# A change to a kernel

A Trainium2 kernel in Tile for eight cores. Each change is traced through the code before it is run; then its result is given, and at the end why.

## The inputs

From the reference program:

~~~python
kernel_name = 'mk_seq_preln_d1_jaxref_r4_785af5'
~~~

The reference program's inputs, by name, type and shape, before any split over the cores:

~~~text
L0_attn_x: bfloat16 [32, 512, 256]
L0_attn_Wq: bfloat16 [256, 256]
L0_attn_Wk: bfloat16 [256, 256]
L0_attn_Wv: bfloat16 [256, 256]
L0_attn_Wu: bfloat16 [256, 256]
L0_attn_bu: bfloat16 [256]
L0_ffn_W_r: bfloat16 [256, 256]
L0_ffn_W_k: bfloat16 [256, 256]
L0_ffn_W_v: bfloat16 [256, 256]
L0_ffn_mu_r: bfloat16 [256]
L0_ffn_mu_k: bfloat16 [256]
~~~

## The kernel

This version passes the check below.

~~~python
import numpy as np
from concourse import bass, mybir
BF = mybir.dt.bfloat16
F32 = mybir.dt.float32
ACT = mybir.ActivationFunctionType
ALU = mybir.AluOpType
NB = 4
T = 512
C = 256
NCORES = 8
def input_shard_spec():
    return {"L0_attn_x": (("core_a", "core_b", "hbm"), None, None)}
def _np_bf16(a):
    return a.astype(mybir.dt.np(BF))
def kernel(tc, ins, outs):
    nc = tc.nc
    x_d = ins["L0_attn_x"]
    out_d = outs[0]
    half = 128
    theta = (1.0 / 10000.0 ** (np.arange(half, dtype=np.float32) / np.float32(half))).astype(np.float32)
    ang = theta[:, None] * np.arange(T, dtype=np.float32)[None, :]
    cs_np = np.stack([np.cos(ang), np.sin(ang)], axis=1).astype(np.float32)
    cs_d = nc.inline_tensor(_np_bf16(cs_np.reshape(128, 2 * T)), name="rope_cs")
    id_d = nc.inline_tensor(_np_bf16(np.eye(128, dtype=np.float32)), name="ident")
    ET = mybir.EngineType
    from contextlib import ExitStack
    with ExitStack() as es:
        const = es.enter_context(tc.tile_pool(name="const", bufs=1))
        wk = es.enter_context(tc.tile_pool(name="wk", bufs=2))
        wkp = es.enter_context(tc.tile_pool(name="wkp", bufs=5))
        ps_s = es.enter_context(tc.tile_pool(name="ps_s", bufs=3, space=bass.MemoryType.PSUM))
        ps_av = es.enter_context(tc.tile_pool(name="ps_av", bufs=1, space=bass.MemoryType.PSUM))
        ps_m = es.enter_context(tc.tile_pool(name="ps_m", bufs=1, space=bass.MemoryType.PSUM))
        every = const.tile([128, 2 * NB, NCORES, 2 * C], BF, name="every")
        cc_ = es.enter_context(tc.collective(replica_groups=[list(range(8))], shared_outs=[every[:]], sems=2 * NB))
        es.enter_context(tc.manual_schedule(engines={ET.PE, ET.Activation, ET.DVE, ET.Pool, ET.SP}))
        def mt(shape, dt, name):
            return ps_m.tile(shape, dt, tag="m", name=name)
        def st_(shape, dt, name):
            return ps_s.tile(shape, dt, tag="s", name=name)
        xt = [const.tile([128, 4, C], BF, name=f"x{b}") for b in range(NB)]
        ident = const.tile([128, 128], BF, name="identb")
        cs = const.tile([128, 2, T], BF, name="cs")
        def load_x(b, t0, t1):
            nc.sync.dma_start(out=xt[b][:, t0:t1, :],
                              in_=x_d[b, 128 * t0:128 * t1].rearrange("(a p) c -> p a c", p=128))
        def load_w(name, perm, eng):
            w = const.tile([128, 2, C], BF, name="w_" + name)
            src = ins[name]
            pat = "(p a) c -> p a c" if perm else "(a p) c -> p a c"
            eng.dma_start(out=w[:], in_=src[:, :].rearrange(pat, a=2))
            return w
        load_x(0, 0, 2)
        w_q = load_w("L0_attn_Wq", True, nc.scalar)
        nc.scalar.dma_start(out=ident[:], in_=id_d[:, :])
        w_k = load_w("L0_attn_Wk", True, nc.scalar)
        load_x(0, 2, 4)
        nc.sync.dma_start(out=cs[:].rearrange("p a t -> p (a t)"), in_=cs_d[:, :])
        w_v = load_w("L0_attn_Wv", False, nc.sync)
        mhalf = const.tile([128, 4], F32, name="mhalf")
        nc.gpsimd.memset(mhalf[:], -0.5)
        qk = [const.tile([128, 4, 2, T], BF, name=f"qk{i}") for i in range(2)]
        va = [const.tile([128, 4, 16, 17], BF, name=f"va{i}") for i in range(2)]
        nc.vector.memset(qk[0][:].rearrange("p a b t -> p (a b t)").bitcast(F32), 0.0)
        nc.gpsimd.memset(va[0][:, :, :, 16:17], 1.0)
        late = {}
        def late_loads():
            for b in range(1, NB):
                load_x(b, 0, 4)
            late["w_u"] = load_w("L0_attn_Wu", False, nc.sync)
            late["wf_r"] = load_w("L0_ffn_W_r", False, nc.sync)
            late["wf_k"] = load_w("L0_ffn_W_k", False, nc.sync)
            late["wf_v"] = load_w("L0_ffn_W_v", False, nc.sync)
            mu = const.tile([128, 2, 2], F32, name="mu")
            nc.gpsimd.dma_start(out=mu[:, 0, :], in_=ins["L0_ffn_mu_r"][:].rearrange("(a p) -> p a", p=128))
            nc.gpsimd.dma_start(out=mu[:, 1, :], in_=ins["L0_ffn_mu_k"][:].rearrange("(a p) -> p a", p=128))
            bu = const.tile([128, C], F32, name="bu")
            nc.gpsimd.dma_start(out=bu[:], in_=ins["L0_attn_bu"][:].unsqueeze(0).broadcast_to([128, C]))
            omu = const.tile([128, 2, 2], F32, name="omu")
            nc.gpsimd.memset(qk[1][:].rearrange("p a b t -> p (a b t)").bitcast(F32), 0.0)
            nc.gpsimd.memset(va[1][:, :, :, 16:17], 1.0)
            nc.gpsimd.tensor_scalar(out=omu[:], in0=mu[:], scalar1=-1.0, scalar2=1.0, op0=ALU.mult, op1=ALU.add)
            late["mu"], late["bu"], late["omu"] = mu, bu, omu
        def transpose_w(w, p):
            for cc in range(2):
                for dd in range(2):
                    nc.tensor.transpose(p[:, cc, dd * 128:(dd + 1) * 128], w[:, dd, cc * 128:(cc + 1) * 128], ident[:])
        def wt_tile(name):
            return const.tile([128, 2, C], BF, name="wt_" + name)
        ffw = {}
        def ffn_u():
            p = mt([128, 2, C], BF, "pw")
            transpose_w(late["w_u"], p)
            ffw["u"] = wt_tile("u")
            nc.vector.tensor_copy(ffw["u"][:], p[:])
        def ffn_mu(key, i):
            p = mt([128, 2, C], BF, "pw")
            transpose_w(late["wf_" + key], p)
            a, bb = wt_tile(key + "a"), wt_tile(key + "b")
            for cc in range(2):
                nc.vector.tensor_scalar_mul(a[:, cc, :], p[:, cc, :], late["mu"][:, i, cc:cc + 1])
                nc.vector.tensor_scalar_mul(bb[:, cc, :], p[:, cc, :], late["omu"][:, i, cc:cc + 1])
            ffw[key + "a"], ffw[key + "b"] = a, bb
        def ffn_v():
            p = mt([128, 2, C], BF, "pw")
            transpose_w(late["wf_v"], p)
            ffw["v"] = wt_tile("v2")
            nc.vector.tensor_scalar_mul(ffw["v"][:], p[:], 0.5)
        def ln_stats(src, n):
            st = wk.tile([128, n, 6], F32, tag=f"st{n}", name="st")
            mv = wk.tile([128, n, 2], F32, tag=f"mv{n}", name="mv")
            rs = wk.tile([128, n], F32, tag=f"rs{n}", name="rs")
            for i in range(n):
                nc.vector.bn_stats(out=st[:, i, :], in_=src[:, i, :])
            for i in range(n):
                nc.vector.bn_aggr(out=mv[:, i, :], in_=st[:, i, :])
            nc.gpsimd.tensor_scalar(out=rs[:], in0=mv[:, :, 1], scalar1=1e-5, scalar2=None, op0=ALU.add)
            nc.gpsimd.tensor_tensor(out=rs[:], in0=rs[:], in1=mhalf[:, :n], op=ALU.pow)
            return mv, rs
        def ln_apply(src, n, out, mv, rs):
            for i in range(n):
                nc.vector.tensor_scalar(out=out[:, i, :], in0=src[:, i, :], scalar1=mv[:, i, 0:1],
                                        scalar2=rs[:, i:i + 1], op0=ALU.subtract, op1=ALU.mult)
        state = {}
        xnT = [None] * NB
        xb = [None] * NB
        def pre_stats(b):
            state["mv"] = ln_stats(xt[b], 4)
        def pre_apply(b):
            xn = wk.tile([128, 4, C], BF, tag="xn", name="xn")
            state["xn"] = xn
            ln_apply(xt[b], 4, xn, *state["mv"])
            pre_xb(b)
        def pre_xb(b):
            xb[b] = wk.tile([128, 4, C], F32, tag="xb", name="xb")
            for t in range(4):
                nc.gpsimd.tensor_tensor(out=xb[b][:, t, :], in0=xt[b][:, t, :], in1=late["bu"][:], op=ALU.add)
        def pre_xnT(b):
            xn = state["xn"]
            p = mt([128, 2, T], BF, "pxt")
            for cc in range(2):
                for t in range(4):
                    nc.tensor.transpose(p[:, cc, t * 128:(t + 1) * 128], xn[:, t, cc * 128:(cc + 1) * 128], ident[:])
            xnT[b] = wk.tile([128, 2, T], BF, tag="xnT", name="xnT")
            nc.vector.tensor_copy(xnT[b][:], p[:])
        def proj(b, w_i, e, p, t0, t1, tt, tt0):
            wt = (wt_q, wt_k)[w_i]
            wtv = wt[:].rearrange("p a (e d) -> p a e d", e=2)
            n = t1 - t0
            for cc in range(2):
                nc.tensor.matmul(p, lhsT=wtv[:, cc, e, :], rhs=xnT[b][:, cc, t0:t1], start=(cc == 0), stop=(cc == 1))
            nc.vector.tensor_tensor(out=tt[:, w_i, 2 * e:2 * e + 2, tt0:tt0 + n],
                                    in0=p.unsqueeze(1).broadcast_to([128, 2, n]), in1=cs[:, :, t0:t1], op=ALU.mult)
        def pre_proj(b, w_i, e):
            if w_i == 0 and e == 0:
                state["tt"] = wk.tile([128, 2, 4, T], BF, tag="ropet", name="ropet")
            p = mt([128, T], F32, "pqk")
            proj(b, w_i, e, p[:], 0, T, state["tt"], 0)
        def rope(b, eng, tt, t0, t1, tag):
            n = t1 - t0
            re = wk.tile([128, 2, n], BF, tag="re" + tag, name="re")
            im = wk.tile([128, 2, n], BF, tag="im" + tag, name="im")
            eng.tensor_tensor(out=re[:], in0=tt[:, :, 0, :], in1=tt[:, :, 3, :], op=ALU.subtract)
            eng.tensor_tensor(out=im[:], in0=tt[:, :, 1, :], in1=tt[:, :, 2, :], op=ALU.add)
            for g in range(4):
                nc.sync.dma_start(out=qk[b % 2][0:128:4, g, :, t0:t1], in_=re[32 * g:32 * g + 32, :, :])
                nc.sync.dma_start(out=qk[b % 2][1:128:4, g, :, t0:t1], in_=im[32 * g:32 * g + 32, :, :])
        def pre_v(b, tp, p=None, eng=None):
            if p is None:
                p = mt([128, 2, C], F32, "pv")
            for t in range(2):
                tok = (2 * tp + t) * 128
                for cc in range(2):
                    nc.tensor.matmul(p[:, t, :], lhsT=xnT[b][:, cc, tok:tok + 128], rhs=wt_v[:, cc, :],
                                     start=(cc == 0), stop=(cc == 1))
            if eng is None:
                nc.vector.tensor_copy(va[b % 2][:, 2 * tp:2 * tp + 2, :, 0:16],
                                      p[:].rearrange("p t (h d) -> p t h d", d=16))
            else:
                nc.scalar.copy(va[b % 2][:, 2 * tp:2 * tp + 2, :, 0:16],
                               p[:].rearrange("p t (h d) -> p t h d", d=16))
        x2T = [None] * NB
        def post_at(u):
            at = state[("attn", u)]
            p = mt([128, 2, 256], BF, "pat")
            for cc in range(2):
                for t in range(2):
                    nc.tensor.transpose(p[:, cc, t * 128:(t + 1) * 128], at[:, t, cc * 128:(cc + 1) * 128], ident[:])
            atT = wk.tile([128, 2, 256], BF, tag="atT", name="atT")
            nc.vector.tensor_copy(atT[:], p[:])
            state[("atT", u)] = atT
        def post_wu(u):
            b, qh = divmod(u, 2)
            atT = state[("atT", u)]
            p2 = mt([128, 2, C], F32, "pwu")
            for t in range(2):
                for cc in range(2):
                    nc.tensor.matmul(p2[:, t, :], lhsT=atT[:, cc, t * 128:(t + 1) * 128], rhs=ffw["u"][:, cc, :],
                                     start=(cc == 0), stop=(cc == 1))
            x1 = wk.tile([128, 2, C], F32, tag="x1", name="x1")
            nc.vector.tensor_tensor(out=x1[:], in0=p2[:], in1=xb[b][:, 2 * qh:2 * qh + 2, :], op=ALU.add)
            state[("x1", u)] = x1
            state["mv2"] = ln_stats(x1, 2)
        def post_apply(u):
            x2n = wk.tile([128, 2, C], BF, tag="x2n", name="x2n")
            ln_apply(state[("x1", u)], 2, x2n, *state["mv2"])
            state["x2n"] = x2n
        def post_x2T(u):
            b, qh = divmod(u, 2)
            x2n = state["x2n"]
            p = mt([128, 2, 256], BF, "px2")
            for cc in range(2):
                for t in range(2):
                    nc.tensor.transpose(p[:, cc, t * 128:(t + 1) * 128], x2n[:, t, cc * 128:(cc + 1) * 128], ident[:])
            if qh == 0:
                x2T[b] = wk.tile([128, 2, 2 + T], BF, tag="x2T", name="x2T")
                nc.vector.memset(x2T[b][:, :, 0:2], 0.0)
            nc.vector.tensor_copy(x2T[b][:, :, 2 + 256 * qh:2 + 256 * qh + 256], p[:])
        def post_k(u, eng=None):
            b, qh = divmod(u, 2)
            o = 2 + 256 * qh
            xx = x2T[b]
            p = mt([128, 2, 256], F32, "pk")
            for f in range(2):
                i = 0
                for w, sh in (("ka", 0), ("kb", 1)):
                    for cc in range(2):
                        nc.tensor.matmul(p[:, f, :], lhsT=ffw[w][:, cc, f * 128:(f + 1) * 128],
                                         rhs=xx[:, cc, o - sh:o - sh + 256], start=(i == 0), stop=(i == 3))
                        i += 1
            rk = wk.tile([128, 2, 256], BF, tag="rk", name="rk")
            nc.vector.tensor_scalar_max(rk[:], p[:], 0.0)
            ks = wk.tile([128, 2, 256], BF, tag="ks", name="ks")
            (eng or nc.gpsimd).tensor_tensor(out=ks[:], in0=rk[:], in1=rk[:], op=ALU.mult)
            state[("ks", u)] = ks
        def post_r(u):
            b, qh = divmod(u, 2)
            o = 2 + 256 * qh
            xx = x2T[b]
            p2 = mt([128, 2, C], F32, "pr")
            for t in range(2):
                i = 0
                for w, sh in (("ra", 0), ("rb", 1)):
                    for cc in range(2):
                        s = o + 128 * t - sh
                        nc.tensor.matmul(p2[:, t, :], lhsT=xx[:, cc, s:s + 128], rhs=ffw[w][:, cc, :],
                                         start=(i == 0), stop=(i == 3))
                        i += 1
            state["pr"] = p2
        def post_tanh(u):
            th = wk.tile([128, 2, C], F32, tag="th", name="th")
            nc.scalar.activation(th[:], state["pr"][:], ACT.Tanh, scale=0.5)
            state[("th", u)] = th
        def post_v2(u):
            b, qh = divmod(u, 2)
            ks, th, x1 = state[("ks", u)], state[("th", u)], state[("x1", u)]
            p = mt([128, 2, C], F32, "pv2")
            for t in range(2):
                for f in range(2):
                    nc.tensor.matmul(p[:, t, :], lhsT=ks[:, f, t * 128:(t + 1) * 128], rhs=ffw["v"][:, f, :],
                                     start=(f == 0), stop=(f == 1))
            o = wk.tile([128, 2, C], F32, tag="o", name="o")
            nc.vector.scalar_tensor_tensor(out=o[:], in0=th[:], scalar=1.0, in1=p[:], op0=ALU.add, op1=ALU.mult)
            y = wk.tile([128, 2 * C], BF, tag="y", name="y")
            nc.vector.tensor_tensor(out=y[:], in0=o[:].rearrange("p a c -> p (a c)"),
                                    in1=x1[:].rearrange("p a c -> p (a c)"), op=ALU.add)
            cc_.remote_dma_broadcast_einops(every[:, u], y[:], remote_sem=cc_.sems[u], repeat="R p f -> S p R f")
        def store(u):
            b, qh = divmod(u, 2)
            cc_.wait_inc(cc_.sems[u], 16, acquire=[every[:, u]])
            for t in range(2):
                o0 = qh * 256 + t * 128
                nc.sync.dma_start(
                    out=out_d[:, o0:o0 + 128, :].rearrange("(r b) p c -> b p r c", b=NB)[b],
                    in_=every[:, u, :, t * C:(t + 1) * C])
        NSLOT = 8 * 2 * NB
        order = [(g, kp) for g in range(4) for kp in range(2)]
        s_tiles = {}
        p_tiles = {}
        def emit_S(k):
            u, i = divmod(k, 8)
            b, qh = divmod(u, 2)
            g, kp = order[i]
            tl = [st_([128, 2, 2, 256], F32, "s") for _ in range(2)]
            for kl in range(2):
                for j in range(4):
                    kc = 2 * kp + kl
                    nc.tensor.matmul(tl[j // 2][:, j % 2, kl, :],
                                     lhsT=qk[b % 2][32 * j:32 * j + 32, g, 1, kc * 128:(kc + 1) * 128],
                                     rhs=qk[b % 2][32 * j:32 * j + 32, g, 0, qh * 256:(qh + 1) * 256],
                                     start=(kl == 0), stop=(kl == 1), skip_group_check=True)
            s_tiles[k] = tl
        def emit_exp(k, h):
            p = wkp.tile([128, 2, 2, 256], BF, tag="p", name="p")
            nc.scalar.activation(p[:], s_tiles[k][h][:], ACT.Exp, scale=0.25)
            p_tiles[(k, h)] = p
        def emit_AV(k, hh):
            u, i = divmod(k, 8)
            b, qh = divmod(u, 2)
            g, kp = order[i]
            if i % 4 == 0 and hh == 0:
                state["av"] = ps_av.tile([128, 2, 8, 17], F32, tag="av", name="av")
            if i == 0 and hh == 0:
                state[("attn", u)] = wk.tile([128, 2, C], BF, tag="attn", name="attn")
            av = state["av"]
            p = p_tiles.pop((k, hh))
            for jj in range(2):
                j = 2 * hh + jj
                for kl in range(2):
                    for t in range(2):
                        first = i % 4 == 0 and j == 0 and kl == 0 and t == 0
                        last = i % 4 == 3 and j == 3 and kl == 1 and t == 1
                        nc.tensor.matmul(av[:, t, 4 * (g % 2) + j, :], lhsT=p[:, jj, kl, t * 128:(t + 1) * 128],
                                         rhs=va[b % 2][:, 2 * kp + kl, 4 * g + j, :], start=first, stop=last,
                                         skip_group_check=True)
            if i % 4 == 3 and hh == 1:
                rc = wk.tile([128, 2, 8, 1], F32, tag="rc", name="rc")
                nc.vector.reciprocal(rc[:], av[:, :, :, 16:17])
                hb = (g // 2) * 128
                nc.vector.tensor_tensor(
                    out=state[("attn", u)][:, :, hb:hb + 128].rearrange("p t (h d) -> p t h d", d=16),
                    in0=av[:, :, :, 0:16], in1=rc[:].broadcast_to([128, 2, 8, 16]), op=ALU.mult)
        jobs = {}
        def at(k, pos, fn):
            jobs.setdefault((k, pos), []).append(fn)
        def run(k, pos):
            for f in jobs.get((k, pos), []):
                f()
        for u in range(2 * NB):
            b, qh = divmod(u, 2)
            k0 = 8 * (u + 1)
            at(k0 + 1, "a", lambda u=u: post_at(u))
            at(k0 + 2, "a", lambda u=u: post_wu(u))
            at(k0 + 3, "a", lambda u=u: post_apply(u))
            at(k0 + 4, "a", lambda u=u: post_x2T(u))
            at(k0 + 5, "a", lambda u=u: post_k(u))
            at(k0 + 6, "a", lambda u=u: post_r(u))
            at(k0 + 6, "t", lambda u=u: post_tanh(u))
            at(k0 + 7, "a", lambda u=u: post_v2(u))
            at(k0 + 9, "b", lambda u=u: store(u))
        at(0, "b", late_loads)
        at(2, "a", ffn_u)
        at(3, "a", lambda: ffn_mu("r", 0))
        at(4, "a", lambda: ffn_mu("k", 1))
        at(5, "a", ffn_v)
        at(5, "b", lambda: pre_xb(0))
        for b in range(1, NB):
            k0 = 16 * (b - 1)
            at(k0 + 1, "b", lambda b=b: pre_stats(b))
            at(k0 + 2, "b", lambda b=b: pre_apply(b))
            at(k0 + 3, "b", lambda b=b: pre_xnT(b))
            at(k0 + 5, "b", lambda b=b: pre_proj(b, 0, 0))
            at(k0 + 6, "b", lambda b=b: pre_proj(b, 0, 1))
            at(k0 + 7, "b", lambda b=b: pre_proj(b, 1, 0))
            at(k0 + 8, "a", lambda b=b: pre_proj(b, 1, 1))
            at(k0 + 9, "b", lambda b=b: rope(b, nc.gpsimd, state["tt"], 0, T, "f"))
            at(k0 + 11, "a", lambda b=b: pre_v(b, 0))
            at(k0 + 12, "b", lambda b=b: pre_v(b, 1))
        pq = st_([128, 2, C], BF, "pwq")
        transpose_w(w_q, pq)
        wt_q = wt_tile("q")
        nc.scalar.copy(wt_q[:], pq[:])
        pk_ = st_([128, 2, C], BF, "pwk")
        transpose_w(w_k, pk_)
        wt_k = wt_tile("k")
        nc.scalar.copy(wt_k[:], pk_[:])
        wt_v = wt_tile("v")
        xnT[0] = wk.tile([128, 2, T], BF, tag="xnT", name="xnT")
        xn0 = wk.tile([128, 4, C], BF, tag="xn", name="xn")
        mvs = [ln_stats(xt[0][:, 2 * h:2 * h + 2, :], 2) for h in range(2)]
        for h in range(2):
            ln_apply(xt[0][:, 2 * h:2 * h + 2, :], 2, xn0[:, 2 * h:2 * h + 2, :], *mvs[h])
            p = mt([128, 2, 256], BF, "pxt")
            for cc in range(2):
                for t in range(2):
                    nc.tensor.transpose(p[:, cc, t * 128:(t + 1) * 128], xn0[:, 2 * h + t, cc * 128:(cc + 1) * 128], ident[:])
            nc.vector.tensor_copy(xnT[0][:, :, 256 * h:256 * h + 256], p[:])
            tt = wk.tile([128, 2, 4, 256], BF, tag="tth", name="tth")
            pp = st_([128, 4, 512], F32, "pqk") if False else None
            for w_i in range(2):
                pp = st_([128, 2, 512], F32, "pqk")
                for e in range(2):
                    proj(0, w_i, e, pp[:, e, 0:256], 256 * h, 256 * h + 256, tt, 0)
            rope(0, nc.vector, tt, 256 * h, 256 * h + 256, "h")
            if h == 0:
                pv = mt([128, 2, C], BF, "pwv")
                transpose_w(w_v, pv)
                nc.scalar.copy(wt_v[:], pv[:])
            pre_v(0, h, eng=nc.scalar)
        emit_S(0)
        emit_exp(0, 0)
        emit_exp(0, 1)
        for k in range(NSLOT + 10):
            if k + 1 < NSLOT:
                emit_S(k + 1)
                emit_exp(k + 1, 0)
            if 1 <= k <= NSLOT:
                emit_AV(k - 1, 1)
            run(k, "a")
            if k < NSLOT:
                emit_AV(k, 0)
            run(k, "b")
            run(k, "t")
            if k + 1 < NSLOT:
                emit_exp(k + 1, 1)
~~~

## The check

Each version is built for the chip and then run in the instruction-level simulator with its race detector on. The run must end, and the outputs must be finite and agree with the reference within bounds. A version can fail by a data race, a semaphore race, a deadlock, NaN or inf, wrong values, a read of memory that it has not written, or a refusal by the build. The simulator fills memory that was never written with NaN and refuses most reads of bytes that still belong to an earlier tile. Tile gives a tile its slot at its first write; tiles of one tag take their slots in the order in which the code first writes them, while other ready work may be reordered; a deadlock over slots is found when the kernel is built.

## Change 1, to the kernel above

~~~diff
--- before.py
+++ after.py
@@ -27,7 +27,7 @@
     with ExitStack() as es:
         const = es.enter_context(tc.tile_pool(name="const", bufs=1))
         wk = es.enter_context(tc.tile_pool(name="wk", bufs=2))
-        wkp = es.enter_context(tc.tile_pool(name="wkp", bufs=5))
+        wkp = es.enter_context(tc.tile_pool(name="wkp", bufs=10))
         ps_s = es.enter_context(tc.tile_pool(name="ps_s", bufs=3, space=bass.MemoryType.PSUM))
         ps_av = es.enter_context(tc.tile_pool(name="ps_av", bufs=1, space=bass.MemoryType.PSUM))
         ps_m = es.enter_context(tc.tile_pool(name="ps_m", bufs=1, space=bass.MemoryType.PSUM))
@@ -76,11 +76,9 @@
             nc.gpsimd.dma_start(out=mu[:, 1, :], in_=ins["L0_ffn_mu_k"][:].rearrange("(a p) -> p a", p=128))
             bu = const.tile([128, C], F32, name="bu")
             nc.gpsimd.dma_start(out=bu[:], in_=ins["L0_attn_bu"][:].unsqueeze(0).broadcast_to([128, C]))
-            omu = const.tile([128, 2, 2], F32, name="omu")
             nc.gpsimd.memset(qk[1][:].rearrange("p a b t -> p (a b t)").bitcast(F32), 0.0)
             nc.gpsimd.memset(va[1][:, :, :, 16:17], 1.0)
-            nc.gpsimd.tensor_scalar(out=omu[:], in0=mu[:], scalar1=-1.0, scalar2=1.0, op0=ALU.mult, op1=ALU.add)
-            late["mu"], late["bu"], late["omu"] = mu, bu, omu
+            late["mu"], late["bu"] = mu, bu
         def transpose_w(w, p):
             for cc in range(2):
                 for dd in range(2):
@@ -93,14 +91,11 @@
             transpose_w(late["w_u"], p)
             ffw["u"] = wt_tile("u")
             nc.vector.tensor_copy(ffw["u"][:], p[:])
-        def ffn_mu(key, i):
+        def ffn_plain(key):
             p = mt([128, 2, C], BF, "pw")
             transpose_w(late["wf_" + key], p)
-            a, bb = wt_tile(key + "a"), wt_tile(key + "b")
-            for cc in range(2):
-                nc.vector.tensor_scalar_mul(a[:, cc, :], p[:, cc, :], late["mu"][:, i, cc:cc + 1])
-                nc.vector.tensor_scalar_mul(bb[:, cc, :], p[:, cc, :], late["omu"][:, i, cc:cc + 1])
-            ffw[key + "a"], ffw[key + "b"] = a, bb
+            ffw[key] = wt_tile(key)
+            nc.vector.tensor_copy(ffw[key][:], p[:])
         def ffn_v():
             p = mt([128, 2, C], BF, "pw")
             transpose_w(late["wf_v"], p)
@@ -143,28 +138,29 @@
                     nc.tensor.transpose(p[:, cc, t * 128:(t + 1) * 128], xn[:, t, cc * 128:(cc + 1) * 128], ident[:])
             xnT[b] = wk.tile([128, 2, T], BF, tag="xnT", name="xnT")
             nc.vector.tensor_copy(xnT[b][:], p[:])
-        def proj(b, w_i, e, p, t0, t1, tt, tt0):
+        def proj(b, w_i, e, p, t0, t1):
             wt = (wt_q, wt_k)[w_i]
             wtv = wt[:].rearrange("p a (e d) -> p a e d", e=2)
+            for cc in range(2):
+                nc.tensor.matmul(p, lhsT=wtv[:, cc, e, :], rhs=xnT[b][:, cc, t0:t1], start=(cc == 0), stop=(cc == 1))
+        def pre_proj(b, w_i, e):
+            if e == 0:
+                state[("tt", w_i)] = wk.tile([128, 4, T], BF, tag="ropet", name="ropet")
+            p = mt([128, T], F32, "pqk")
+            proj(b, w_i, e, p[:], 0, T)
+            eo = wk.tile([128, T], BF, tag="eo", name="eo")
+            nc.vector.tensor_copy(eo[:], p[:])
+            nc.vector.tensor_tensor(out=state[("tt", w_i)][:, 2 * e:2 * e + 2, :],
+                                    in0=eo[:].unsqueeze(1).broadcast_to([128, 2, T]), in1=cs[:], op=ALU.mult)
+        def rope(b, w_i, eng_re, eng_im, tt, t0, t1, tag, q2=None):
             n = t1 - t0
-            for cc in range(2):
-                nc.tensor.matmul(p, lhsT=wtv[:, cc, e, :], rhs=xnT[b][:, cc, t0:t1], start=(cc == 0), stop=(cc == 1))
-            nc.vector.tensor_tensor(out=tt[:, w_i, 2 * e:2 * e + 2, tt0:tt0 + n],
-                                    in0=p.unsqueeze(1).broadcast_to([128, 2, n]), in1=cs[:, :, t0:t1], op=ALU.mult)
-        def pre_proj(b, w_i, e):
-            if w_i == 0 and e == 0:
-                state["tt"] = wk.tile([128, 2, 4, T], BF, tag="ropet", name="ropet")
-            p = mt([128, T], F32, "pqk")
-            proj(b, w_i, e, p[:], 0, T, state["tt"], 0)
-        def rope(b, eng, tt, t0, t1, tag):
-            n = t1 - t0
-            re = wk.tile([128, 2, n], BF, tag="re" + tag, name="re")
-            im = wk.tile([128, 2, n], BF, tag="im" + tag, name="im")
-            eng.tensor_tensor(out=re[:], in0=tt[:, :, 0, :], in1=tt[:, :, 3, :], op=ALU.subtract)
-            eng.tensor_tensor(out=im[:], in0=tt[:, :, 1, :], in1=tt[:, :, 2, :], op=ALU.add)
-            for g in range(4):
-                nc.sync.dma_start(out=qk[b % 2][0:128:4, g, :, t0:t1], in_=re[32 * g:32 * g + 32, :, :])
-                nc.sync.dma_start(out=qk[b % 2][1:128:4, g, :, t0:t1], in_=im[32 * g:32 * g + 32, :, :])
+            re = wk.tile([128, n], BF, tag="re" + tag, name="re")
+            im = wk.tile([128, n], BF, tag="im" + tag, name="im")
+            eng_re.tensor_tensor(out=re[:], in0=tt[:, 0, :], in1=tt[:, 3, :], op=ALU.subtract)
+            eng_im.tensor_tensor(out=im[:], in0=tt[:, 1, :], in1=tt[:, 2, :], op=ALU.add)
+            for r, (t_, q_) in enumerate(((re, nc.sync), (im, q2 or nc.sync))):
+                q_.dma_start(out=qk[b % 2][r:128:4, :, w_i, t0:t1],
+                             in_=t_[:].rearrange("(g m) t -> m g t", g=4))
         def pre_v(b, tp, p=None, eng=None):
             if p is None:
                 p = mt([128, 2, C], F32, "pv")
@@ -215,37 +211,45 @@
             if qh == 0:
                 x2T[b] = wk.tile([128, 2, 2 + T], BF, tag="x2T", name="x2T")
                 nc.vector.memset(x2T[b][:, :, 0:2], 0.0)
-            nc.vector.tensor_copy(x2T[b][:, :, 2 + 256 * qh:2 + 256 * qh + 256], p[:])
-        def post_k(u, eng=None):
-            b, qh = divmod(u, 2)
             o = 2 + 256 * qh
             xx = x2T[b]
+            nc.vector.tensor_copy(xx[:, :, o:o + 256], p[:])
+            dx = wk.tile([128, 2, 256], BF, tag="dx", name="dx")
+            state["dx"] = dx
+            nc.gpsimd.tensor_tensor(out=dx[:], in0=xx[:, :, o:o + 256], in1=xx[:, :, o - 1:o + 255], op=ALU.subtract)
+            xk = wk.tile([128, 2, 256], BF, tag="xk", name="xk")
+            xr = wk.tile([128, 2, 256], BF, tag="xr", name="xr")
+            state[("xk", u)], state[("xr", u)] = xk, xr
+            for cc in range(2):
+                nc.gpsimd.tensor_scalar(out=xr[:, cc, :], in0=dx[:, cc, :], scalar1=late["mu"][:, 0, cc:cc + 1],
+                                        scalar2=None, op0=ALU.mult)
+            nc.gpsimd.tensor_tensor(out=xr[:], in0=xr[:], in1=xx[:, :, o - 1:o + 255], op=ALU.add)
+        def post_xk(u):
+            b, qh = divmod(u, 2)
+            o = 2 + 256 * qh
+            dx, xx, xk = state["dx"], x2T[b], state[("xk", u)]
+            for cc in range(2):
+                nc.vector.scalar_tensor_tensor(out=xk[:, cc, :], in0=dx[:, cc, :], scalar=late["mu"][:, 1, cc:cc + 1],
+                                               in1=xx[:, cc, o - 1:o + 255], op0=ALU.mult, op1=ALU.add)
+        def post_k(u):
+            xk = state[("xk", u)]
             p = mt([128, 2, 256], F32, "pk")
             for f in range(2):
-                i = 0
-                for w, sh in (("ka", 0), ("kb", 1)):
-                    for cc in range(2):
-                        nc.tensor.matmul(p[:, f, :], lhsT=ffw[w][:, cc, f * 128:(f + 1) * 128],
-                                         rhs=xx[:, cc, o - sh:o - sh + 256], start=(i == 0), stop=(i == 3))
-                        i += 1
+                for cc in range(2):
+                    nc.tensor.matmul(p[:, f, :], lhsT=ffw["k"][:, cc, f * 128:(f + 1) * 128],
+                                     rhs=xk[:, cc, :], start=(cc == 0), stop=(cc == 1))
+            ks = wk.tile([128, 2, 256], BF, tag="ks", name="ks")
             rk = wk.tile([128, 2, 256], BF, tag="rk", name="rk")
             nc.vector.tensor_scalar_max(rk[:], p[:], 0.0)
-            ks = wk.tile([128, 2, 256], BF, tag="ks", name="ks")
-            (eng or nc.gpsimd).tensor_tensor(out=ks[:], in0=rk[:], in1=rk[:], op=ALU.mult)
+            nc.vector.tensor_tensor(out=ks[:], in0=rk[:], in1=rk[:], op=ALU.mult)
             state[("ks", u)] = ks
         def post_r(u):
-            b, qh = divmod(u, 2)
-            o = 2 + 256 * qh
-            xx = x2T[b]
+            xr = state[("xr", u)]
             p2 = mt([128, 2, C], F32, "pr")
             for t in range(2):
-                i = 0
-                for w, sh in (("ra", 0), ("rb", 1)):
-                    for cc in range(2):
-                        s = o + 128 * t - sh
-                        nc.tensor.matmul(p2[:, t, :], lhsT=xx[:, cc, s:s + 128], rhs=ffw[w][:, cc, :],
-                                         start=(i == 0), stop=(i == 3))
-                        i += 1
+                for cc in range(2):
+                    nc.tensor.matmul(p2[:, t, :], lhsT=xr[:, cc, 128 * t:128 * t + 128], rhs=ffw["r"][:, cc, :],
+                                     start=(cc == 0), stop=(cc == 1))
             state["pr"] = p2
         def post_tanh(u):
             th = wk.tile([128, 2, C], F32, tag="th", name="th")
@@ -275,12 +279,15 @@
                     in_=every[:, u, :, t * C:(t + 1) * C])
         NSLOT = 8 * 2 * NB
         order = [(g, kp) for g in range(4) for kp in range(2)]
+        order0 = [(g, kp) for kp in range(2) for g in range(4)]
+        def gk(k):
+            return order0[k] if k < 8 else order[k % 8]
         s_tiles = {}
         p_tiles = {}
         def emit_S(k):
             u, i = divmod(k, 8)
             b, qh = divmod(u, 2)
-            g, kp = order[i]
+            g, kp = gk(k)
             tl = [st_([128, 2, 2, 256], F32, "s") for _ in range(2)]
             for kl in range(2):
                 for j in range(4):
@@ -297,29 +304,35 @@
         def emit_AV(k, hh):
             u, i = divmod(k, 8)
             b, qh = divmod(u, 2)
-            g, kp = order[i]
-            if i % 4 == 0 and hh == 0:
+            g, kp = gk(k)
+            if (g % 2, kp, hh) == (0, 0, 0):
                 state["av"] = ps_av.tile([128, 2, 8, 17], F32, tag="av", name="av")
-            if i == 0 and hh == 0:
-                state[("attn", u)] = wk.tile([128, 2, C], BF, tag="attn", name="attn")
+                if g == 0:
+                    state[("attn", u)] = wk.tile([128, 2, C], BF, tag="attn", name="attn")
             av = state["av"]
             p = p_tiles.pop((k, hh))
             for jj in range(2):
                 j = 2 * hh + jj
                 for kl in range(2):
                     for t in range(2):
-                        first = i % 4 == 0 and j == 0 and kl == 0 and t == 0
-                        last = i % 4 == 3 and j == 3 and kl == 1 and t == 1
+                        first = (g % 2, kp, j, kl, t) == (0, 0, 0, 0, 0)
+                        last = (g % 2, kp, j, kl, t) == (1, 1, 3, 1, 1)
                         nc.tensor.matmul(av[:, t, 4 * (g % 2) + j, :], lhsT=p[:, jj, kl, t * 128:(t + 1) * 128],
                                          rhs=va[b % 2][:, 2 * kp + kl, 4 * g + j, :], start=first, stop=last,
                                          skip_group_check=True)
-            if i % 4 == 3 and hh == 1:
+            if (g % 2, kp, hh) == (1, 1, 1):
                 rc = wk.tile([128, 2, 8, 1], F32, tag="rc", name="rc")
                 nc.vector.reciprocal(rc[:], av[:, :, :, 16:17])
                 hb = (g // 2) * 128
                 nc.vector.tensor_tensor(
                     out=state[("attn", u)][:, :, hb:hb + 128].rearrange("p t (h d) -> p t h d", d=16),
                     in0=av[:, :, :, 0:16], in1=rc[:].broadcast_to([128, 2, 8, 16]), op=ALU.mult)
+        av_plan = {k: ([], [(k - 1, 1), (k, 0)]) for k in range(NSLOT + 1)}
+        for k in range(4, NSLOT + 1, 4):
+            av_plan[k] = ([(k - 1, 1)], [(k, 0)] if k < NSLOT else [])
+        av_plan.update({0: ([], [(0, 0)]), 1: ([], [(0, 1), (1, 0)]), 2: ([], [(1, 1)]), 3: ([], []), 4: ([], [(4, 0)]),
+                        5: ([], [(4, 1), (5, 0)]), 6: ([(5, 1)], [(2, 0), (2, 1)]),
+                        7: ([], [(3, 0), (3, 1), (6, 0)]), 8: ([(6, 1), (7, 0), (7, 1)], [(8, 0)])})
         jobs = {}
         def at(k, pos, fn):
             jobs.setdefault((k, pos), []).append(fn)
@@ -327,35 +340,37 @@
             for f in jobs.get((k, pos), []):
                 f()
         for u in range(2 * NB):
-            b, qh = divmod(u, 2)
             k0 = 8 * (u + 1)
             at(k0 + 1, "a", lambda u=u: post_at(u))
             at(k0 + 2, "a", lambda u=u: post_wu(u))
-            at(k0 + 3, "a", lambda u=u: post_apply(u))
+            at(k0 + 3, "c", lambda u=u: post_apply(u))
             at(k0 + 4, "a", lambda u=u: post_x2T(u))
-            at(k0 + 5, "a", lambda u=u: post_k(u))
-            at(k0 + 6, "a", lambda u=u: post_r(u))
-            at(k0 + 6, "t", lambda u=u: post_tanh(u))
-            at(k0 + 7, "a", lambda u=u: post_v2(u))
-            at(k0 + 9, "b", lambda u=u: store(u))
+            at(k0 + 5, "c", lambda u=u: post_xk(u))
+            at(k0 + 6, "a", lambda u=u: post_k(u))
+            at(k0 + 7, "a", lambda u=u: post_r(u))
+            at(k0 + 7, "t", lambda u=u: post_tanh(u))
+            at(k0 + 8, "b", lambda u=u: post_v2(u))
+            at(k0 + 11, "b", lambda u=u: store(u))
         at(0, "b", late_loads)
-        at(2, "a", ffn_u)
-        at(3, "a", lambda: ffn_mu("r", 0))
-        at(4, "a", lambda: ffn_mu("k", 1))
-        at(5, "a", ffn_v)
+        at(4, "a", ffn_u)
+        at(5, "a", lambda: ffn_plain("k"))
+        at(6, "a", lambda: ffn_plain("r"))
+        at(7, "b", ffn_v)
         at(5, "b", lambda: pre_xb(0))
         for b in range(1, NB):
             k0 = 16 * (b - 1)
-            at(k0 + 1, "b", lambda b=b: pre_stats(b))
-            at(k0 + 2, "b", lambda b=b: pre_apply(b))
-            at(k0 + 3, "b", lambda b=b: pre_xnT(b))
-            at(k0 + 5, "b", lambda b=b: pre_proj(b, 0, 0))
-            at(k0 + 6, "b", lambda b=b: pre_proj(b, 0, 1))
-            at(k0 + 7, "b", lambda b=b: pre_proj(b, 1, 0))
-            at(k0 + 8, "a", lambda b=b: pre_proj(b, 1, 1))
-            at(k0 + 9, "b", lambda b=b: rope(b, nc.gpsimd, state["tt"], 0, T, "f"))
-            at(k0 + 11, "a", lambda b=b: pre_v(b, 0))
-            at(k0 + 12, "b", lambda b=b: pre_v(b, 1))
+            d = 3 if b == 1 else 0
+            at(k0 + d, "c", lambda b=b: pre_stats(b))
+            at(k0 + 1 + d, "c", lambda b=b: pre_apply(b))
+            at(k0 + 3 + d, "b", lambda b=b: pre_xnT(b))
+            at(k0 + 4 + d, "b", lambda b=b: pre_proj(b, 0, 0))
+            at(k0 + 5 + d, "b", lambda b=b: pre_proj(b, 0, 1))
+            at(k0 + 5 + d, "b", lambda b=b: rope(b, 0, nc.gpsimd, nc.gpsimd, state[("tt", 0)], 0, T, "f"))
+            at(k0 + 7 + d, "b", lambda b=b: pre_proj(b, 1, 0))
+            at(k0 + 8 + d, "a", lambda b=b: pre_proj(b, 1, 1))
+            at(k0 + 8 + d, "b", lambda b=b: rope(b, 1, nc.gpsimd, nc.vector, state[("tt", 1)], 0, T, "f"))
+            at(k0 + 11, "b", lambda b=b: pre_v(b, 0))
+            at(k0 + 13, "a", lambda b=b: pre_v(b, 1))
         pq = st_([128, 2, C], BF, "pwq")
         transpose_w(w_q, pq)
         wt_q = wt_tile("q")
@@ -368,37 +383,46 @@
         xnT[0] = wk.tile([128, 2, T], BF, tag="xnT", name="xnT")
         xn0 = wk.tile([128, 4, C], BF, tag="xn", name="xn")
         mvs = [ln_stats(xt[0][:, 2 * h:2 * h + 2, :], 2) for h in range(2)]
-        for h in range(2):
+        def half_xnT(h):
             ln_apply(xt[0][:, 2 * h:2 * h + 2, :], 2, xn0[:, 2 * h:2 * h + 2, :], *mvs[h])
             p = mt([128, 2, 256], BF, "pxt")
             for cc in range(2):
                 for t in range(2):
                     nc.tensor.transpose(p[:, cc, t * 128:(t + 1) * 128], xn0[:, 2 * h + t, cc * 128:(cc + 1) * 128], ident[:])
             nc.vector.tensor_copy(xnT[0][:, :, 256 * h:256 * h + 256], p[:])
-            tt = wk.tile([128, 2, 4, 256], BF, tag="tth", name="tth")
-            pp = st_([128, 4, 512], F32, "pqk") if False else None
-            for w_i in range(2):
-                pp = st_([128, 2, 512], F32, "pqk")
-                for e in range(2):
-                    proj(0, w_i, e, pp[:, e, 0:256], 256 * h, 256 * h + 256, tt, 0)
-            rope(0, nc.vector, tt, 256 * h, 256 * h + 256, "h")
-            if h == 0:
-                pv = mt([128, 2, C], BF, "pwv")
-                transpose_w(w_v, pv)
-                nc.scalar.copy(wt_v[:], pv[:])
-            pre_v(0, h, eng=nc.scalar)
+        def half_proj(h, w_i, alloc):
+            tt = wk.tile([128, 4, 256], BF, tag=f"tth{w_i}", name="tth")
+            for e in range(2):
+                pp = alloc([128, 256], F32, "pqk")
+                proj(0, w_i, e, pp[:], 256 * h, 256 * h + 256)
+                nc.vector.tensor_tensor(out=tt[:, 2 * e:2 * e + 2, :], in0=pp[:].unsqueeze(1).broadcast_to([128, 2, 256]),
+                                        in1=cs[:, :, 256 * h:256 * h + 256], op=ALU.mult)
+            rope(0, w_i, nc.vector, nc.vector, tt, 256 * h, 256 * h + 256, f"h{w_i}", q2=nc.scalar if h == 0 else None)
+        half_xnT(0)
+        half_proj(0, 0, st_)
+        half_proj(0, 1, st_)
+        pv = mt([128, 2, C], BF, "pwv")
+        transpose_w(w_v, pv)
+        nc.scalar.copy(wt_v[:], pv[:])
+        pre_v(0, 0, eng=nc.scalar)
         emit_S(0)
         emit_exp(0, 0)
         emit_exp(0, 1)
-        for k in range(NSLOT + 10):
+        half_xnT(1)
+        at(0, "a", lambda: half_proj(1, 1, mt))
+        at(1, "a", lambda: half_proj(1, 0, mt))
+        at(2, "a", lambda: pre_v(0, 1))
+        for k in range(NSLOT + 12):
             if k + 1 < NSLOT:
                 emit_S(k + 1)
                 emit_exp(k + 1, 0)
-            if 1 <= k <= NSLOT:
-                emit_AV(k - 1, 1)
+            pa, pb = av_plan.get(k, ([], []))
+            for w in pa:
+                emit_AV(*w)
+            run(k, "c")
             run(k, "a")
-            if k < NSLOT:
-                emit_AV(k, 0)
+            for w in pb:
+                emit_AV(*w)
             run(k, "b")
             run(k, "t")
             if k + 1 < NSLOT:
~~~

### Trace

1. The hunks in order.
 - `wkp` goes from 5 to 10 slots, tag `p`.
 - `omu` goes.
 - `ffn_mu` becomes `ffn_plain`, which makes one tile through `wt_tile(key)` in pool `const`.
 - `proj`, `pre_proj` and `rope` are split by `w_i`: new tag `eo`, smaller `ropet`, `re`/`im`, and one DMA per part into `qk`.
 - `post_x2T` gains `dx`, `xk`, `xr`; `post_xk` is new; `post_k` and `post_r` use two matmuls per half.
 - `order0`, `gk` and `av_plan` reorder slots 0 to 7; the flags of `av` follow (g, kp).
 - Jobs move, with a new position "c"; the store is at k0+11 and the loop has 12 extra trips.
 - The prologue becomes `half_xnT` and `half_proj`, part of it in trips 0 to 2.

2. `p` slots. Tile (k,h) is number 2k+h. In trip 6, `emit_exp(7, 0)` is traced while 4,5,6,7 (slots 2 and 3), 11, 12 and 13 are unread or just being read. That is seven, and the new one makes eight of ten. Even under strict rotation, number 14 would wait for number 4, read by AV(2,0) in trip 6. The PE reaches that after S(7), AV(5,1) and the transposes of `ffn_plain("r")`, none of which reads what exp(7,0) writes. Number 16 would wait for 6, read in trip 7, likewise ahead of its need. No cycle.

3. `av` groups. `order0` gives slots 0..7 as (0,0),(1,0),(2,0),(3,0),(0,1),(1,1),(2,1),(3,1). The plan runs slots 0,1,4,5 first, ending with (5,1) before trip 6's (2,0), and then 2,3,6,7, ending with (7,1) before (8,0). `first` is true at slot 0 and at slot 2, `last` at slots 5 and 7, so only one group is open in the single `av` bank. The Trainium skill's PSUM page says `first_mm` clears the bits of the whole bank; later columns then find clear bits and overwrite. Groups at k=8 and later keep the old sequence. Closed by `first = (g % 2, kp, j, kl, t) == (0, 0, 0, 0, 0)`.

4. Are operands of early slots ready? S(0) to S(3) use keys 0..255 and queries 0..255, from half 0. S(4) is emitted in trip 3; K half 1 comes from `half_proj(1, 1, mt)` in trip 0. Q half 1 comes in trip 1, before S(8) in trip 7. `va[0]` chunks 2 and 3 come from `pre_v(0, 1)` in trip 2, before AV(4,0). Each is ordered by the tile accesses.

5. PSUM space: `s` is 3 tiles of 2 banks, `av` one, `m` one, so 8. `pr` is written at k0+7 "a" and read by tanh at "t", with `pre_proj(2,1,0)` taking `m` at trip 23 "b". The PE waits for ACT's tanh, and ACT holds only exp(24,0) ahead of it, whose S(24) the PE issued at the start of the trip. No cycle.

6. `xb`, two slots. `pre_xb(1)` runs in trip 4 and `pre_xb(0)` in trip 5. `pre_xb(2)` is now in trip 17 "c", while `xb[0]` is last read by `post_wu(1)` in trip 18. Pool waits for DVE's x1 of trip 18. Does that x1 need later Pool work? It needs `atT` (PE, DVE) and `ffw["u"]`; its own `rs` follows it. With slots taken from those free, this only waits.

7. The new DMA: `in_=t_[:].rearrange("(g m) t -> m g t", g=4)` with SBUF source `[128, n]`. Dim 0 is m (32 partitions), and dim 1 steps 32 whole partitions. The Trainium skill's DMA page names this form: it builds and runs, but on the chip later dims are applied inside the partition's row, so the data is mis-addressed. If the simulator follows the chip, g = 1..3 read unrelated bytes. Whether it models that is not shown by the lines, so this is a real but uncertain fault at run time, after the build.

8. The new FFN operands. `late["mu"]` is F32, written by two Pool DMAs in trip 0, and read as a `[P, 1]` scalar on Pool and DVE. `xx[:, :, o - 1:o + 255]` for qh=0 starts at column 1, zeroed by the memset of columns 0:2; for qh=1 it starts at 257, the previous half's last column. `xr` = mu·(x − prev) + prev equals the former mu/omu pair. `omu` has no reader left. All operands are in SBUF and legal for Pool.

9. `ffn_plain("k")` does `ffw[key] = wt_tile(key)`, and `wt_tile` is `const.tile([128, 2, C], BF, name="wt_" + name)`. The name is therefore `wt_k`. The prologue has `wt_k = wt_tile("k")`: the same name. Do the two share a slot? No tag is passed. `const` has `bufs=1`, and `xt` is four tiles of one line separated only by `name=f"x{b}"`, so in this pool the name serves as the tag. Formerly the FFN names were `ra`, `rb`, `ka`, `kb`, and V used `wt_tile("v2")` beside the prologue's `wt_tile("v")`, so no two met. Now `wt_k` occurs twice on one slot. `ffn_plain("r")` gives `wt_r`, which is unique.

10. What follows. The projection's `wt_k` is written first, by ACT in the prologue. The FFN's `wt_k` is first written in trip 5 by DVE, `nc.vector.tensor_copy(ffw[key][:], p[:])`. Its slot is free only when every reader of the first is done. Those readers are `proj(b, 1, e, ...)`: prologue, trip 0, trips 10 and 11 for b=1, 23 and 24 for b=2, and 39 and 40 for b=3.

11. Can DVE wait that long? `manual_schedule` covers PE, Activation, DVE, Pool and SP, so DVE stops at its trip 5 copy. On the PE, trip 6 "a" runs `ffn_plain("r")`, whose `m` tile needs the sole `m` slot. That slot is held by trip 5's `pw` until the blocked copy reads it. The PE therefore stops in trip 6 and never reaches trip 10, let alone trip 40. DVE waits for PE, and PE waits for DVE.

12. Trailing places. The last store is for u=7 at 64+11=75, inside `range(76)`; `sems[u]` and the count 16 are unchanged. `ropet`, `eo`, `dx`, `xk` and `xr` each have two slots and at most two live tiles.

13. Weighing. The shared `wt_k` slot closes a cycle on every schedule, and slot deadlocks are found when the kernel is built, ahead of any run. The partition-stepping DMA could show only in the run. The forecast is a deadlock over the slot of `wt_k`, reported by the build.

Verdict before the run: it deadlocks (chance of passing: 7 in 100).

### Result

The version deadlocked.

~~~text
concourse.bass_interp.DeadlockException: Deadlock detected!
Tile wt_k_462 (needed by I-463, InstTensorCopy from kernel.py::98) is waiting for a slot of tag 'wt_k' (without tag= or offset=, a tile's tag is its name) of pool 'const' (bufs=1); all of that tag's slots are held by wt_k_154.
Tile pw_510 (needed by I-511, InstMatmult from kernel.py::85) is waiting for a slot of tag 'm' of pool 'ps_m' (bufs=1); all of that tag's slots are held by pw_457.
If the tiles on a line above must be live at the same time, raise bufs= for their tag or give some of them another tag.
Core 0, ins I-508, InstReciprocal from kernel.py::325 deadlocked waiting for instruction I-463, InstTensorCopy from kernel.py::98 to start in instruction I-508
Core 0, ins I-509, InstTensorTensor from kernel.py::327 deadlocked waiting for instruction I-508, InstReciprocal from kernel.py::325 to complete in instruction I-509
Core 0, ins I-512, InstMatmult from kernel.py::85 deadlocked waiting for instruction I-511, InstMatmult from kernel.py::85 to start in instruction I-512
Core 0, ins I-513, InstMatmult from kernel.py::85 deadlocked waiting for instruction I-512, InstMatmult from kernel.py::85 to start in instruction I-513
Core 0, ins I-516, InstTensorCopy from kernel.py::98 deadlocked waiting for instruction I-512, InstMatmult from kernel.py::85 to complete in instruction I-516
Core 0, ins I-516, InstTensorCopy from kernel.py::98 deadlocked waiting for instruction I-514, InstMatmult from concourse/kernels/
~~~

## Trying a fix

Steps 9 to 11 found this fault. In the message, wt_k_462 is the FFN tile, wt_k_154 the projection tile that holds the slot, and pw_510 is step 11's blocked tile behind pw_457. The FFN tiles need names of their own; wt_r follows the same scheme.

~~~diff
--- before.py
+++ after.py
@@ -95,5 +95,5 @@
             p = mt([128, 2, C], BF, "pw")
             transpose_w(late["wf_" + key], p)
-            ffw[key] = wt_tile(key)
+            ffw[key] = wt_tile("f" + key)
             nc.vector.tensor_copy(ffw[key][:], p[:])
         def ffn_v():
~~~

The tiles become wt_fk and wt_fr, names found nowhere else in const, so the trip 5 copy needs no release of the projection's wt_k and frees pw for trip 6. One more 1 KiB slot per partition fits in the space left. The remaining risk is step 7's DMA source, whose second dimension steps 32 partitions. The build traced it without a refusal, but the run may still show wrong data. A pass is likelier than not. Chance of passing: 77 in 100.

The patched version was refused by the build.

~~~text
ValueError: I-198: the build refuses the DMA traced at kernel.py:162. Dim 1 of its source access pattern on re_194, [[256, 32], [8192, 4], [1, 256]] ([step, count] in elements), steps 32 partitions, but only dim 0's step may select partitions of SB. Step partitions in dim 0 only: reorder the other side of the copy instead, or issue one DMA for each step of dim 1.
~~~

### A second try, on top of the first

The first deadlock is gone, and a second fault that it hid now shows, the one step 7 named. Line 162 is the DMA in rope. The source t_[:].rearrange("(g m) t -> m g t", g=4) of re_194, a [128, 256] tile, gives m the step 256 and count 32, and g the step 32 * 256 = 8192 and count 4. So dim 1 steps 32 partitions, which only dim 0 may do. The change set this off by folding the loop over g into one DMA; im and the full-width calls of rope take the same line. A repair must send partition 32 * g + m to qk partition 4 * m + r, block g. One DMA per g does this with the source t_[32 * g:32 * g + 32, :]; the split by w_i, the two queues and the smaller tiles stay.

~~~diff
--- before.py
+++ after.py
@@ -160,6 +160,7 @@
             eng_im.tensor_tensor(out=im[:], in0=tt[:, 1, :], in1=tt[:, 2, :], op=ALU.add)
             for r, (t_, q_) in enumerate(((re, nc.sync), (im, q2 or nc.sync))):
-                q_.dma_start(out=qk[b % 2][r:128:4, :, w_i, t0:t1],
-                             in_=t_[:].rearrange("(g m) t -> m g t", g=4))
+                for g in range(4):
+                    q_.dma_start(out=qk[b % 2][r:128:4, g, w_i, t0:t1],
+                                 in_=t_[32 * g:32 * g + 32, :])
         def pre_v(b, tp, p=None, eng=None):
             if p is None:
~~~

Each source now has 32 partitions in dim 0 and a contiguous row, and each destination steps 4 partitions in dim 0 only, as in the passing kernel. Every rope call issues 8 DMAs, 4 for each part. No other printed DMA steps partitions of SBUF in a later dim. A further hidden fault in the reordered slots remains possible, but steps 2 to 6 found none, so a pass is likely. Chance of passing: 86 in 100.

The patched version passed the check.

The run confirms both patches together; the patched version was not run on a chip. They cure the faults: the FFN weights have slots of their own, and each DMA source steps partitions in dim 0 only. Given up is the single DMA per part: a `rope` call issues 8 instead of 2. The first forecast's "The build traced it without a refusal" gave no assurance: that build stopped at the deadlock, and the next refused the DMA.

## Why change 1 failed

The deadlock message gives the deciding rule: "without tag= or offset=, a tile's tag is its name". Before the change the FFN names were `ra`, `rb`, `ka` and `kb`, and `wt_tile("v2")` stood beside `wt_tile("v")`, so no name built by `wt_tile` occurred twice. Both weights must be live together, so each needs its own slot.

The second fault has its rule in the build's refusal: "only dim 0's step may select partitions of SB". The loop over `g`, with its 32-partition slices, had kept `rope` within that rule. The Trainium skill's DMA page states the same limit for the chip, where a later step is applied inside the partition's row.

On a chip. The build stops while the instructions are being ordered, so no program exists and nothing reaches a chip.

The trace in hindsight. The forecast of the first result was right. Step 9 decided it by spelling out the name that `wt_tile(key)` builds, and step 11 closed the cycle through the single `m` slot.

Step 9 inferred from the `x{b}` tiles that a name serves as the tag; the message states it. The trips in step 10 and the slot counts in steps 2 and 5 hold.

Step 7 found the second fault but placed it wrongly: "a real but uncertain fault at run time, after the build". Step 13 repeated this with "could show only in the run". Once the deadlock was gone, the build itself refused `"(g m) t -> m g t"` on an SBUF source, so whether the simulator models the view never came into play. The patched version no longer has that view.

To carry over. When a change renames tiles made through a helper that builds the name from a key, write out every resulting name and look for a repeat within one pool: without a tag or an offset, tiles of one name share its `bufs` slots. If one repeats, check whether more of its tiles than `bufs` must be live at once; with `bufs=1`, whether the earlier tile still has readers after the later one's first write. When a change folds several DMAs into one, write out the SBUF side's steps: only dim 0 may step partitions.
